# A change to a kernel

A Trainium2 kernel in raw Bass. Each change is traced through the code before it is run; then its result is given, and at the end why.

## The inputs

From the reference program:

~~~python
kernel_name = 'mk_flamingo_gated_d1_seqx_r8_04e664'
~~~

The reference program's inputs, by name, type and shape:

~~~text
x: float32 [32, 64, 512]
ctx_1024: float32 [32, 64, 128]
g_xattn: float32 [1]
g_ffn: float32 [1]
L0_xattn_Wq: float32 [64, 64]
L0_xattn_Wk: float32 [64, 64]
L0_xattn_Wv: float32 [64, 64]
L0_xattn_Wskip: float32 [64, 64]
L0_ffn_A: float32 [64, 16, 512]
L0_ffn_B: float32 [64, 512, 16]
L0_ffn_Wr: float32 [64, 512]
~~~

## The kernel

This version passes the check below. Parts that the changes do not touch are left out, as marked.

~~~python
from contextlib import ExitStack
import concourse.bass as bass
from concourse import mybir
F32 = mybir.dt.float32
F32R = mybir.dt.float32r
ALU = mybir.AluOpType
ACT = mybir.ActivationFunctionType
AX_X = mybir.AxisListType.X
P = 128
EPS = 1e-5
REPLACED = -3.0e38
FFN_SCALING = 32.0 / 16
class Tile:
    def __init__(self, number, rounds=None):
        self.number, self.rounds = number, rounds
    def __add__(self, k):
        return Tile(self.number + k, self.rounds)
    @property
    def parity(self):
        return self.number % 2
    def count(self, per_tile, more=0):
        fixed = per_tile * self.number + more
        return fixed if self.rounds is None else self.rounds * (2 * per_tile) + fixed
    def pair_count(self, per_pair, more=0):
        fixed = per_pair * (self.number // 2) + more
        return fixed if self.rounds is None else self.rounds * per_pair + fixed
    def dma_count(self, more=0):
        return self.pair_count(16, 16 * more)
def after(engine, semaphore, value):
    if not isinstance(value, int) or value > 0:
        engine.wait_ge(semaphore, value)
def after_apart(engine, semaphore, value):
    after(engine, semaphore, value)
    engine.nop(nofuse=True)
def flamingo_block(nc, x, ctx, g_xattn, g_ffn, Wq, Wk, Wv, Wskip, A, B, Wr, out):
    batches, C, N = x.shape
    M = ctx.shape[2]
    K, RANK, D = A.shape
    TILES = batches * C // P
    NCH = N // P
    DCH = D // P
    KR = K * RANK
    KCH = KR // P
    RPC = P // K
    TOP = 8
    FIRST_FULL, LAST_FULL = 4, TILES - 2
    PREPARED = 2
    ROUNDS = (LAST_FULL - FIRST_FULL + 1) // 2
    x_t = x.rearrange("(t b) c n -> t (b c) n", b=2)
# ... lines 50 to 53 left out
    with ExitStack() as stack:
        def sb(name, shape, dt=F32):
            return stack.enter_context(nc.sbuf_tensor(name, shape, dt))
        def bank(name):
            return stack.enter_context(nc.psum_tensor(name, [P, 512], F32))
        def sem(name):
            return stack.enter_context(nc.semaphore(name))
# ... lines 61 to 68 left out
        ident = sb("ident", [P, P])
# ... lines 70 to 73 left out
        ws_bd = sb("ws_bd", [P, P])
        ws_hi = sb("ws_hi", [P, P], F32R)
        ws_lo = sb("ws_lo", [P, P], F32R)
        wr_t = sb("wr_t", [P, DCH, K])
        a_hi = sb("a_hi", [P, DCH, KR], F32R)
        a_lo = sb("a_lo", [P, DCH, KR], F32R)
        b_hi = sb("b_hi", [P, KCH, D], F32R)
        b_lo = sb("b_lo", [P, KCH, D], F32R)
        minus_half = sb("minus_half", [P, 1])
# ... lines 83 to 102 left out
        x1_held = [sb(f"x1_held{u}", [P, N]) for u in range(2)]
        stats2 = sb("stats2", [P, 6])
        mean_var2 = sb("mean_var2", [P, 2])
        rstd2 = sb("rstd2", [P, 2])
        xf = sb("xf", [P, N])
        xft = sb("xft", [P, NCH, P])
        xft_hi = sb("xft_hi", [P, NCH, 2 * P], F32R)
        xft_lo = sb("xft_lo", [P, NCH, 2 * P], F32R)
        scores = sb("scores", [P, K])
# ... lines 112 to 118 left out
        gate_rec = sb("gate_rec", [P, 1])
        gates = sb("gates", [P, 2, K])
        gates_t = sb("gates_t", [P, 2 * P])
        hg = sb("hg", [P, 2, 4 * P])
        hgt_hi = sb("hgt_hi", [P, KCH, 2 * P], F32R)
        hgt_lo = sb("hgt_lo", [P, KCH, 2 * P], F32R)
        result = [sb(f"result{u}", [P, N]) for u in range(2)]
        ps_e = [bank("ps_e0"), bank("ps_e1")]
        ps_pt = bank("ps_pt")
        ps_yx = bank("ps_yx")
        ps_gv = bank("ps_gv")
        ps_h = [bank("ps_h0"), bank("ps_h1")]
        ps_out = bank("ps_out")
        ps_result = [ps_h[0], ps_out]
        ps_scores = [ps_out, ps_h[1]]
        ps_gates = [ps_h[1], ps_out]
        v_blocks = "p (q c) -> p q c"
        qk_in = sem("qk_in")
        g_in = sem("g_in")
# ... lines 138 to 147 left out
        zeroed = sem("zeroed")
        qk_t = sem("qk_t")
        vs_t = sem("vs_t")
        wr_transposed = sem("wr_transposed")
        a_t = sem("a_t")
        qk_ready = sem("qk_ready")
        wv_ready = sem("wv_ready")
        ws_ready = sem("ws_ready")
        wr_t_made = sem("wr_t_made")
        a_hi_made = sem("a_hi_made")
        a_lo_made = sem("a_lo_made")
        b_hi_made = sem("b_hi_made")
        b_lo_made = sem("b_lo_made")
# ... lines 161 to 165 left out
        xf_turned = sem("xf_turned")
        scores_made = sem("scores_made")
        gates_turned = sem("gates_turned")
        h_made = sem("h_made")
        out_made = sem("out_made")
# ... lines 171 to 175 left out
        xft_hi_made = sem("xft_hi_made")
        gate_exp_made = sem("gate_exp_made")
        hgt_hi_made = sem("hgt_hi_made")
        held = sem("held")
        ln1_step = sem("ln1_step")
        xn_made = sem("xn_made")
        g_lo_made = sem("g_lo_made")
# ... lines 183 to 186 left out
        x1_made = sem("x1_made")
        ln2_step = sem("ln2_step")
        xf_made = sem("xf_made")
        xft_made = sem("xft_made")
        xft_lo_made = sem("xft_lo_made")
        top_step = sem("top_step")
        gates_t_made = sem("gates_t_made")
        hg_made = sem("hg_made")
        hgt_lo_made = sem("hgt_lo_made")
        result_made = sem("result_made")
        rstd1_step = sem("rstd1_step")
        xn_lo_made = sem("xn_lo_made")
        norm_made = sem("norm_made")
        rstd2_step = sem("rstd2_step")
        def stages(number):
            return (PREPARED <= number + 1 < TILES,) + tuple(0 <= number - back < TILES for back in range(4))
        def steps(engine, step):
# ... lines 204 to 208 left out
            for i in range(FIRST_FULL + 2 * ROUNDS, TILES + 3):
                step(Tile(i), *stages(i))
        def is_step(i, number):
            return i.rounds is None and i.number == number
        a_banks = [ps_h[1], ps_out, ps_h[0]]
        A_GROUPS = 2 * DCH
        b_view = b_raw[:].rearrange("p c (d j r) -> p c j d r", j=KCH, r=RPC)
        def a_group(g):
            return g % DCH, g // DCH
# ... lines 218 to 240 left out
            def step(i, prep, attend, route, second, third):
                o = i + -3
                if attend and (i.rounds is not None or i.number + 2 < TILES):
                    after(sp, v_made, i.count(1, 1))
                    t2 = (i + 2).count(1)
                    sp.dma_start(ct[i.parity][:], ctx_t[t2]).then_inc(ctx_in[i.parity], 16)
                if third:
                    after(sp, result_made, o.count(1, 1))
                    sp.dma_start(out_t[o.count(1)], result[o.parity][:]).then_inc(stored, 16)
                if attend and (i.rounds is not None or i.number + 2 < TILES):
                    after(sp, x1_made, i.count(1, 1))
                    sp.dma_start(xt[i.parity][:], x_t[t2]).then_inc(x_in[i.parity], 16)
# ... lines 253 to 261 left out
            def split_b(c):
                pool.wait_ge(b_hi_made, c + 1)
                nc.gpsimd.tensor_tensor(b_lo[:, :, c * P:(c + 1) * P], b_view[:, c, :, :, 0],
                                        b_hi[:, :, c * P:(c + 1) * P].bitcast(F32), ALU.subtract).then_inc(b_lo_made, 1)
# ... lines 266 to 270 left out
            def split_xn(p):
                after(pool, xn_hi_made, p.count(1, 1))
                nc.gpsimd.tensor_tensor(xn_lo[p.parity][:], xn[:], xn_hi[p.parity][:].bitcast(F32), ALU.subtract).then_inc(xn_lo_made, 1)
# ... lines 274 to 299 left out
        def _(act):
# ... lines 301 to 304 left out
            def split_a(groups):
                for g in groups:
                    c, half = a_group(g)
                    col = half * 512
                    act.wait_ge(a_t, g + 1)
                    nc.scalar.activation(a_hi[:, c, col:col + 512], a_banks[g % 3][:], ACT.Copy).then_inc(a_hi_made, 1)
            def split_b(c):
                act.wait_ge(b_in[c], 16 * RPC)
                nc.scalar.activation(b_hi[:, :, c * P:(c + 1) * P], b_view[:, c, :, :, 0], ACT.Copy).then_inc(b_hi_made, 1)
            def split_xn(p):
                after(act, xn_made, p.count(1, 1))
                nc.scalar.activation(xn_hi[p.parity][:], xn[:], ACT.Copy).then_inc(xn_hi_made, 1)
            def split_g(p, bank):
                after(act, g_made, p.count(1, 1))
                for b in range(2):
                    g = nc.scalar.activation(g_hi[p.parity][b * C:(b + 1) * C, b, :], bank[b * C:(b + 1) * C, 0:M], ACT.Copy)
                g.then_inc(g_hi_made, 1)
            def split_v(p, bank):
                after(act, v_made, p.count(1, 1))
                nc.scalar.activation(v_hi[p.parity][:].rearrange(v_blocks, c=C)[:, ::3, :],
                                     bank[:, P:2 * P].rearrange(v_blocks, c=C), ACT.Copy).then_inc(v_hi_made, 1)
            act.wait_ge(zeroed, 8)
            split_xn(Tile(0))
            split_g(Tile(0), ps_gv)
            split_g(Tile(1), ps_h[1])
            split_v(Tile(0), ps_out)
            act.wait_ge(wr_transposed, 1)
            nc.scalar.activation(wr_t[:], ps_pt[:, 0:DCH * K].rearrange("p (c k) -> p c k", c=DCH), ACT.Copy).then_inc(wr_t_made, 1)
            split_xn(Tile(1))
            split_v(Tile(1), ps_h[0])
            def step(i, prep, attend, route, second, third):
                f, t, pair = i + -1, i + -2, i + (-2 - i.parity)
                def exps(s):
                    after(act, max_made, i.count(2, s + 1))
                    after(act, norm_made, i.count(2, s - 1))
                    for q in range(4):
                        e = nc.scalar.activation(prob[:, s, q], ps_e[s][:, q * M:(q + 1) * M], ACT.Exp,
                                                 bias=minus_max[:, s, q:q + 1], accum_out=prob_sum[:, s, q:q + 1])
                    e.then_inc(exp_made, 1)
                def high_hg(g):
                    after(act, hg_made, pair.pair_count(4, g + 1))
                    if g == 0:
                        after(act, out_made, pair.count(1))
                    nc.scalar.activation(hgt_hi[:, 2 * g:2 * g + 2, :].rearrange("p j t -> p (j t)"), hg[:, g % 2, :],
                                         ACT.Copy).then_inc(hgt_hi_made, 1)
                def pt_half(s):
                    after(act, pt_made, i.count(2, s + 1))
                    nc.scalar.activation(pt_hi[:, :, s * 256:(s + 1) * 256], ps_pt[:].rearrange("p (b n) -> p b n", b=2), ACT.Copy).then_inc(pt_hi_made, 1)
                def high_xft():
                    after(act, xft_made, f.count(1, 1))
                    after(act, h_made, f.pair_count(4))
                    nc.scalar.activation(xft_hi[:, :, f.parity * P:(f.parity + 1) * P], xft[:], ACT.Copy).then_inc(xft_hi_made, 1)
                odd = i.parity == 1
                if attend:
                    exps(0)
                if odd and third:
                    high_hg(2)
                if route and not odd:
                    high_xft()
                if attend:
                    exps(1)
# ... lines 366 to 371 left out
                if second:
                    after(act, x1_made, t.count(1, 1))
                    after(act, result_made, (i + -4).count(1, 1))
                    nc.scalar.activation(x1_held[i.parity][:], x1[i.parity][:], ACT.Copy).then_inc(held, 1)
                if odd and third:
                    high_hg(3)
                if attend:
                    pt_half(0)
                if route and odd:
                    high_xft()
                if is_step(i, 0):
                    split_a(range(0, 2))
                if route:
# ... lines 385 to 394 left out
                if is_step(i, 1):
                    split_b(2)
                    split_b(3)
                if not odd and second:
                    high_hg(0)
                    high_hg(1)
            steps(act, step)
        @block.vector
        def _(dve):
# ... lines 404 to 411 left out
            def split_a(groups):
                for g in groups:
                    c, half = a_group(g)
                    col = half * 512
                    dve.wait_ge(a_hi_made, g + 1)
                    nc.vector.tensor_tensor(a_lo[:, c, col:col + 512], a_banks[g % 3][:],
                                            a_hi[:, c, col:col + 512].bitcast(F32), ALU.subtract).then_inc(a_lo_made, 1)
            def split_g(p, bank):
                for b in range(2):
                    own = slice(b * C, (b + 1) * C)
                    g = nc.vector.tensor_tensor(g_lo[p.parity][own, b, :], bank[own, 0:M], g_hi[p.parity][own, b, :].bitcast(F32), ALU.subtract)
                g.then_inc(g_lo_made, 1)
            def split_v(p, bank):
                nc.vector.tensor_tensor(v_lo[p.parity][:].rearrange(v_blocks, c=C)[:, ::3, :], bank[:, P:2 * P].rearrange(v_blocks, c=C),
                                        v_hi[p.parity][:].bitcast(F32).rearrange(v_blocks, c=C)[:, ::3, :], ALU.subtract).then_inc(v_lo_made, 1)
            def statistics(p):
                after(dve, x_in[p.parity], p.dma_count(1))
                nc.vector.bn_stats(stats1[:], xt[p.parity][:]).then_inc(ln1_step, 1)
                after_apart(dve, ln1_step, p.count(2, 1))
                nc.vector.bn_aggr(mean_var1[:], stats1[:]).then_inc(ln1_step, 1)
            def normalize(p):
                after(dve, rstd1_step, p.count(2, 2))
                after(dve, ln1_step, p.count(2, 2))
                after(dve, xn_lo_made, p.count(1))
                nc.vector.tensor_scalar(xn[:], xt[p.parity][:], mean_var1[:, 0:1], rstd1[:, 0:1], ALU.subtract, ALU.mult).then_inc(xn_made, 1)
# ... lines 437 to 453 left out
            for b in range(2):
                own = slice(b * C, (b + 1) * C)
                nc.vector.tensor_scalar(ws_bd[own, own], ps_e[1][own, C:2 * C], tanh_g[own, 0:1], None, ALU.mult).then_inc(ws_ready, 1)
            statistics(Tile(1))
            dve.wait_ge(g_hi_made, 2)
            split_g(Tile(1), ps_h[1])
            normalize(Tile(1))
            dve.wait_ge(ws_ready, 2)
            nc.vector.tensor_copy(ws_hi[:], ws_bd[:]).then_inc(ws_ready, 1)
            dve.wait_ge(ws_ready, 3)
            nc.vector.tensor_tensor(ws_lo[:], ws_bd[:], ws_hi[:].bitcast(F32), ALU.subtract).then_inc(ws_ready, 1)
            def rest_of_setup():
                dve.wait_ge(v_hi_made, 1)
                split_v(Tile(0), ps_out)
                dve.wait_ge(v_hi_made, 2)
                split_v(Tile(1), ps_h[0])
            def step(i, prep, attend, route, second, third):
                p, f, o = i + 1, i + -1, i + -3
                pair = i + (-2 - i.parity)
                def multiply(g):
                    after(dve, h_made, pair.pair_count(4, g + 1))
                    after(dve, hgt_lo_made, pair.pair_count(4, g - 1))
                    if g == 0:
                        dve.wait_ge(gates_t_made, pair.count(1, 2))
                    nc.vector.tensor_tensor(hg[:, g % 2, :].rearrange("p (j t) -> p j t", j=2),
                                            ps_h[g % 2][:].rearrange("p (j t) -> p j t", j=2),
                                            gates_t[:].unsqueeze(1).to_broadcast([P, 2, 2 * P]), ALU.mult).then_inc(hg_made, 1)
                def low_hg(g):
                    after(dve, hgt_hi_made, pair.pair_count(4, g + 1))
                    if g == 0:
                        after(dve, out_made, pair.count(1))
                    nc.vector.tensor_tensor(hgt_lo[:, 2 * g:2 * g + 2, :].rearrange("p j t -> p (j t)"), hg[:, g % 2, :],
                                            hgt_hi[:, 2 * g:2 * g + 2, :].rearrange("p j t -> p (j t)").bitcast(F32),
                                            ALU.subtract).then_inc(hgt_lo_made, 1)
                def largest(s):
                    after(dve, e_made, i.count(2, s + 1))
                    nc.vector.tensor_reduce(minus_max[:, s, :], ps_e[s][:].rearrange("p (q m) -> p q m", q=4),
                                            axis=AX_X, op=ALU.max, negate=True).then_inc(max_made, 1)
                def reciprocals(s):
                    after(dve, exp_made, i.count(2, s + 1))
                    nc.vector.reciprocal(prob_rec[:, s, :], prob_sum[:, s, :]).then_inc(rec_made, 1)
                def pt_half(s):
                    after(dve, pt_hi_made, i.count(2, s + 1))
                    half = slice(s * 256, (s + 1) * 256)
                    nc.vector.tensor_tensor(pt_lo[:, :, half], ps_pt[:].rearrange("p (b n) -> p b n", b=2),
                                            pt_hi[:, :, half].bitcast(F32), ALU.subtract).then_inc(pt_lo_made, 1)
                def normalize_x1():
                    after(dve, rstd2_step, f.count(2, 2))
                    after(dve, ln2_step, f.count(2, 2))
                    nc.vector.tensor_scalar(xf[:], x1[f.parity][:], mean_var2[:, 0:1], rstd2[:, 0:1], ALU.subtract, ALU.mult).then_inc(xf_made, 1)
                def copy_xft():
                    after(dve, xf_turned, f.count(1, 1))
                    after(dve, scores_made, f.count(1))
                    after(dve, xft_lo_made, f.count(1))
                    nc.vector.tensor_copy(xft[:].rearrange("p c t -> p (c t)"), ps_yx[:]).then_inc(xft_made, 1)
                def low_xft():
                    after(dve, xft_hi_made, f.count(1, 1))
                    after(dve, h_made, f.pair_count(4))
                    own = slice(f.parity * P, (f.parity + 1) * P)
                    nc.vector.tensor_tensor(xft_lo[:, :, own], xft[:], xft_hi[:, :, own].bitcast(F32), ALU.subtract).then_inc(xft_lo_made, 1)
                def finish():
                    after(dve, out_made, o.count(1, 1))
                    after(dve, held, o.count(1, 1))
                    after(dve, stored, o.count(16))
                    nc.vector.tensor_tensor(result[o.parity][:], ps_result[o.parity][:], x1_held[o.parity][:], ALU.add).then_inc(result_made, 1)
                def top_scores():
                    after(dve, scores_made, f.count(1, 1))
                    nc.vector.tensor_copy(scores[:], ps_scores[f.parity][:, 0:K]).then_inc(top_step, 1)
                    after_apart(dve, top_step, f.count(9, 1))
                    nc.vector.max(top16[:, 0:TOP], scores[:]).then_inc(top_step, 1)
                    after_apart(dve, top_step, f.count(9, 2))
                    nc.vector.match_replace(scores_less8[:], top16[:, 0:TOP], scores[:], REPLACED).then_inc(top_step, 1)
                    after_apart(dve, top_step, f.count(9, 3))
                    nc.vector.max(top16[:, TOP:2 * TOP], scores_less8[:]).then_inc(top_step, 1)
                    nc.vector.tensor_scalar(minus_top[:], top16[:, 0:1], -1.0, None, ALU.mult).then_inc(top_step, 1)
                    after_apart(dve, top_step, f.count(9, 5))
                    nc.vector.match_replace(scores_less16[:], top16[:, TOP:2 * TOP], scores_less8[:], REPLACED).then_inc(top_step, 1)
# ... lines 531 to 547 left out
                    multiply(2)
                if attend:
                    largest(1)
                if route:
                    copy_xft()
                if is_step(i, 0):
                    rest_of_setup()
                if attend:
                    reciprocals(0)
                if odd and third:
                    low_hg(2)
                if is_step(i, 1):
                    split_a(range(6, A_GROUPS))
                if prep:
                    after(dve, v_hi_made, p.count(1, 1))
                    split_g(p, ps_gv)
                    split_v(p, ps_gv)
                    statistics(p)
                if route and not odd:
                    low_xft()
                if attend:
                    reciprocals(1)
                if odd and third:
                    multiply(3)
                if not odd and third:
                    finish()
                if route:
                    top_scores()
                if odd and third:
                    low_hg(3)
                if attend:
                    pt_half(0)
                if route and odd:
                    low_xft()
                if is_step(i, 0):
                    split_a(range(0, 2))
                if route:
                    make_gates()
                if prep:
                    normalize(p)
                if attend:
                    pt_half(1)
                if is_step(i, 0):
                    split_a(range(2, 5))
                if odd and third:
                    finish()
                if route:
                    after(dve, gates_turned, f.count(1, 1))
                    nc.vector.tensor_copy(gates_t[:, f.parity * P:(f.parity + 1) * P], ps_gates[f.parity][:, 0:P]).then_inc(gates_t_made, 1)
                if not odd and second:
                    multiply(0)
                    multiply(1)
# ... lines 600 to 614 left out
        def _(pe):
# ... lines 616 to 632 left out
            def g_product(p, bank):
                after(pe, ctx_in[p.parity], p.dma_count(1))
                nc.tensor.matmul(bank[:, 0:M], qk_bd[:], ct[p.parity][:], start=True, stop=True).then_inc(g_made, 1)
            def v_product(p, bank):
                nc.tensor.matmul(bank[:, P:2 * P], ct[p.parity][:], wv_bd[:], start=True, stop=True).then_inc(v_made, 1)
            pe.wait_ge(qk_ready, 2)
            g_product(Tile(0), ps_gv)
            g_product(Tile(1), ps_h[1])
            pe.wait_ge(wv_ready, 2)
            v_product(Tile(0), ps_out)
            pe.wait_ge(wr_in, 16)
            for c in range(DCH):
                w = nc.tensor.transpose(ps_pt[:, c * K:(c + 1) * K], wr[:, c * P:(c + 1) * P], ident[0:K, 0:K])
            w.then_inc(wr_transposed, 1)
            v_product(Tile(1), ps_h[0])
            pe.wait_ge(zeroed, 11)
            pe.wait_ge(ws_ready, 2)
            def split_product(dst, hi_l, lo_l, hi_r, lo_r, start, stop):
                nc.tensor.matmul(dst, hi_l, hi_r, start=start, stop=False)
                nc.tensor.matmul(dst, hi_l, lo_r, start=False, stop=False)
                return nc.tensor.matmul(dst, lo_l, hi_r, start=False, stop=stop)
            def step(i, prep, attend, route, second, third):
# ... lines 655 to 672 left out
                def xf_transposes():
                    after(pe, xf_made, f.count(1, 1))
                    for c in range(NCH):
                        w = nc.tensor.transpose(ps_yx[:, c * P:(c + 1) * P], xf[:, c * P:(c + 1) * P], ident[:])
                    w.then_inc(xf_turned, 1)
                def score_product():
                    after(pe, xft_made, f.count(1, 1))
                    after(pe, gates_t_made, f.count(1))
                    for c in range(DCH):
                        w = nc.tensor.matmul(ps_scores[f.parity][:, 0:K], xft[:, c], wr_t[:, c], start=c == 0, stop=c == DCH - 1)
                    w.then_inc(scores_made, 1)
                def gate_transpose():
                    after(pe, top_step, f.count(9, 9))
                    if odd and third:
                        after(pe, hg_made, pair.pair_count(4, 4))
                    if not odd:
                        after(pe, result_made, (i + -3).count(1, 1))
                    nc.tensor.transpose(ps_gates[f.parity][:, 0:P], gates[:].rearrange("p r k -> p (r k)"), ident[:]).then_inc(gates_turned, 1)
                def hidden(g):
                    if g == 0:
                        after(pe, xft_lo_made, pair.count(1, 2))
                        after(pe, result_made, pair.count(1, -1))
                    if g == 1:
                        after(pe, top_step, pair.count(9, 10))
                    if g >= 2:
                        after(pe, hg_made, pair.pair_count(4, g - 1))
                    for n in range(2):
                        rows = slice((2 * g + n) * P, (2 * g + n + 1) * P)
                        for c in range(DCH):
                            w = split_product(ps_h[g % 2][:, n * 2 * P:(n + 1) * 2 * P], a_hi[:, c, rows], a_lo[:, c, rows],
                                              xft_hi[:, c], xft_lo[:, c], c == 0, c == DCH - 1)
                    w.then_inc(h_made, 1)
                def out_quarter(pair, n):
                    t, half = n // 2, n % 2
                    after(pe, hgt_lo_made, pair.pair_count(4, 2 * half + 2))
                    if n == 0:
                        after(pe, hg_made, pair.pair_count(4, 3))
                    if n == 2 and route:
                        after(pe, top_step, f.count(9, 1))
                    own = slice(t * P, (t + 1) * P)
                    for j in range(4 * half, 4 * half + 4):
                        w = split_product(ps_result[t][:], hgt_hi[:, j, own], hgt_lo[:, j, own], b_hi[:, j], b_lo[:, j], j == 0, j == KCH - 1)
                    if half == 1:
                        w.then_inc(out_made, 1)
                def large_product(n):
                    if not odd and second:
                        hidden(n)
                    if odd and third:
                        out_quarter(pair, n)
                odd = i.parity == 1
                if attend:
                    after(pe, xn_lo_made, i.count(1, 1))
                    after(pe, g_lo_made, i.count(1, 1))
                    energies(0)
# ... lines 727 to 732 left out
                    after(pe, v_lo_made, p.count(1))
                    g_product(p, ps_gv)
                    v_product(p, ps_gv)
                if is_step(i, 3):
                    pe.wait_ge(b_lo_made, DCH)
                if third:
                    if odd:
                        hidden(3)
                    elif second:
                        out_quarter(pair + -2, 3)
                if route:
                    if is_step(i, 1):
                        pe.wait_ge(a_lo_made, A_GROUPS)
                    score_product()
                if is_step(i, 0):
                    pe.wait_ge(wr_t_made, 1)
                if attend:
                    prob_transposes(0)
                if is_step(i, 0):
                    pe.wait_ge(v_lo_made, 2)
                    a_transposes(range(0, 2))
# ... lines 754 to 758 left out
                    pe.wait_ge(ws_ready, 4)
                large_product(1)
                if route:
                    gate_transpose()
                if attend:
                    after(pe, xft_made, i.count(1))
                    split_product(ps_yx[:], ws_hi[:], ws_lo[:], xn_hi[u][:], xn_lo[u][:], True, False)
                    after(pe, v_lo_made, i.count(1, 1))
                    after(pe, pt_lo_made, i.count(2, 2))
# ... lines 768 to 777 left out
INPUTS = ["x", "ctx_1024", "g_xattn", "g_ffn", "L0_xattn_Wq", "L0_xattn_Wk", "L0_xattn_Wv", "L0_xattn_Wskip",
          "L0_ffn_A", "L0_ffn_B", "L0_ffn_Wr"]
def kernel(**inputs):
# ... lines 781 to 785 left out
    for name in INPUTS:
        a = np.ascontiguousarray(inputs[name])
        arrays[f"in_{name}"] = a
        args.append(nc.dram_tensor(f"in_{name}", a.shape, mybir.dt.from_np(a.dtype), kind="ExternalInput").ap())
    out = nc.dram_tensor("out_x", arrays["in_x"].shape, F32, kind="ExternalOutput").ap()
# ... lines 791 to 794 left out
~~~

## The check

Each version is built for the chip and then run in the instruction-level simulator with its race detector on. The run must end, and the outputs must be finite and agree with the reference within bounds. A version can fail by a data race, a semaphore race, a deadlock, NaN or inf, wrong values, a read of memory that it has not written, or a refusal by the build. The simulator fills memory that was never written with NaN and refuses most reads of bytes that still belong to an earlier tile. The race detector takes semaphore waits and drains, with what follows from them, as order. Queue order serves between TensorE's matmuls and transposes, except in the row-tile case below; on another engine it does not order a compute instruction's write after an earlier compute instruction's read, whatever the distance. It also counts as data races, when nothing orders them, two engines on one PSUM bank and 32-partition quadrant, reads included; two matmuls from different row tiles of one tiling mode into one bank and quadrant; and two Pool instructions in which different Q7 cores both read or both write the same 16 partitions, the cores being counted from each operand's start partition. A wait on an engine's compute instruction covers its earlier compute instructions. Most reads of SBUF or PSUM bytes last written under another tensor's name are refused, padding included.

## Change 1, to the kernel above

~~~diff
--- before.py
+++ after.py
@@ -43,6 +43,8 @@
     KCH = KR // P
     RPC = P // K
     TOP = 8
+    FIRST_ROWS = 2 * P
+    GROUPS = 3
     FIRST_FULL, LAST_FULL = 4, TILES - 2
     PREPARED = 2
     ROUNDS = (LAST_FULL - FIRST_FULL + 1) // 2
@@ -74,9 +76,8 @@
         ws_bd = sb("ws_bd", [P, P])
         ws_hi = sb("ws_hi", [P, P], F32R)
         ws_lo = sb("ws_lo", [P, P], F32R)
-        wr_t = sb("wr_t", [P, DCH, K])
-        a_hi = sb("a_hi", [P, DCH, KR], F32R)
-        a_lo = sb("a_lo", [P, DCH, KR], F32R)
+        a_hi = sb("a_hi", [P, DCH, K + KR], F32R)
+        a_lo = sb("a_lo", [P, DCH, K + KR], F32R)
         b_hi = sb("b_hi", [P, KCH, D], F32R)
         b_lo = sb("b_lo", [P, KCH, D], F32R)
         minus_half = sb("minus_half", [P, 1])
@@ -105,7 +106,6 @@
         mean_var2 = sb("mean_var2", [P, 2])
         rstd2 = sb("rstd2", [P, 2])
         xf = sb("xf", [P, N])
-        xft = sb("xft", [P, NCH, P])
         xft_hi = sb("xft_hi", [P, NCH, 2 * P], F32R)
         xft_lo = sb("xft_lo", [P, NCH, 2 * P], F32R)
         scores = sb("scores", [P, K])
@@ -119,6 +119,7 @@
         gate_rec = sb("gate_rec", [P, 1])
         gates = sb("gates", [P, 2, K])
         gates_t = sb("gates_t", [P, 2 * P])
+        hg_first = sb("hg_first", [P, FIRST_ROWS])
         hg = sb("hg", [P, 2, 4 * P])
         hgt_hi = sb("hgt_hi", [P, KCH, 2 * P], F32R)
         hgt_lo = sb("hgt_lo", [P, KCH, 2 * P], F32R)
@@ -127,11 +128,10 @@
         ps_pt = bank("ps_pt")
         ps_yx = bank("ps_yx")
         ps_gv = bank("ps_gv")
-        ps_h = [bank("ps_h0"), bank("ps_h1")]
+        ps_s = bank("ps_s")
+        ps_h0 = bank("ps_h0")
         ps_out = bank("ps_out")
-        ps_result = [ps_h[0], ps_out]
-        ps_scores = [ps_out, ps_h[1]]
-        ps_gates = [ps_h[1], ps_out]
+        ps_h = [ps_h0, ps_out, ps_h0]
         v_blocks = "p (q c) -> p q c"
         qk_in = sem("qk_in")
         g_in = sem("g_in")
@@ -148,12 +148,13 @@
         zeroed = sem("zeroed")
         qk_t = sem("qk_t")
         vs_t = sem("vs_t")
-        wr_transposed = sem("wr_transposed")
+        wr_t = sem("wr_t")
         a_t = sem("a_t")
         qk_ready = sem("qk_ready")
         wv_ready = sem("wv_ready")
         ws_ready = sem("ws_ready")
-        wr_t_made = sem("wr_t_made")
+        wr_hi_made = sem("wr_hi_made")
+        wr_lo_made = sem("wr_lo_made")
         a_hi_made = sem("a_hi_made")
         a_lo_made = sem("a_lo_made")
         b_hi_made = sem("b_hi_made")
@@ -176,6 +177,7 @@
         xft_hi_made = sem("xft_hi_made")
         gate_exp_made = sem("gate_exp_made")
         hgt_hi_made = sem("hgt_hi_made")
+        first_hi_made = sem("first_hi_made")
         held = sem("held")
         ln1_step = sem("ln1_step")
         xn_made = sem("xn_made")
@@ -187,12 +189,13 @@
         x1_made = sem("x1_made")
         ln2_step = sem("ln2_step")
         xf_made = sem("xf_made")
-        xft_made = sem("xft_made")
         xft_lo_made = sem("xft_lo_made")
         top_step = sem("top_step")
         gates_t_made = sem("gates_t_made")
+        hg_first_made = sem("hg_first_made")
         hg_made = sem("hg_made")
         hgt_lo_made = sem("hgt_lo_made")
+        first_lo_made = sem("first_lo_made")
         result_made = sem("result_made")
         rstd1_step = sem("rstd1_step")
         xn_lo_made = sem("xn_lo_made")
@@ -210,7 +213,7 @@
                 step(Tile(i), *stages(i))
         def is_step(i, number):
             return i.rounds is None and i.number == number
-        a_banks = [ps_h[1], ps_out, ps_h[0]]
+        a_banks = [ps_s, ps_out, ps_h0]
         A_GROUPS = 2 * DCH
         b_view = b_raw[:].rearrange("p c (d j r) -> p c j d r", j=KCH, r=RPC)
         def a_group(g):
@@ -305,7 +308,7 @@
             def split_a(groups):
                 for g in groups:
                     c, half = a_group(g)
-                    col = half * 512
+                    col = K + half * 512
                     act.wait_ge(a_t, g + 1)
                     nc.scalar.activation(a_hi[:, c, col:col + 512], a_banks[g % 3][:], ACT.Copy).then_inc(a_hi_made, 1)
             def split_b(c):
@@ -326,12 +329,12 @@
             act.wait_ge(zeroed, 8)
             split_xn(Tile(0))
             split_g(Tile(0), ps_gv)
-            split_g(Tile(1), ps_h[1])
+            split_g(Tile(1), ps_s)
             split_v(Tile(0), ps_out)
-            act.wait_ge(wr_transposed, 1)
-            nc.scalar.activation(wr_t[:], ps_pt[:, 0:DCH * K].rearrange("p (c k) -> p c k", c=DCH), ACT.Copy).then_inc(wr_t_made, 1)
+            act.wait_ge(wr_t, 1)
+            nc.scalar.activation(a_hi[:, :, 0:K], ps_pt[:, 0:DCH * K].rearrange("p (c k) -> p c k", c=DCH), ACT.Copy).then_inc(wr_hi_made, 1)
             split_xn(Tile(1))
-            split_v(Tile(1), ps_h[0])
+            split_v(Tile(1), ps_h0)
             def step(i, prep, attend, route, second, third):
                 f, t, pair = i + -1, i + -2, i + (-2 - i.parity)
                 def exps(s):
@@ -342,24 +345,30 @@
                                                  bias=minus_max[:, s, q:q + 1], accum_out=prob_sum[:, s, q:q + 1])
                     e.then_inc(exp_made, 1)
                 def high_hg(g):
-                    after(act, hg_made, pair.pair_count(4, g + 1))
+                    after(act, hg_made, pair.pair_count(GROUPS, g + 1))
                     if g == 0:
                         after(act, out_made, pair.count(1))
-                    nc.scalar.activation(hgt_hi[:, 2 * g:2 * g + 2, :].rearrange("p j t -> p (j t)"), hg[:, g % 2, :],
+                    nc.scalar.activation(hgt_hi[:, 2 * g + 2:2 * g + 4, :].rearrange("p j t -> p (j t)"), hg[:, g % 2, :],
                                          ACT.Copy).then_inc(hgt_hi_made, 1)
                 def pt_half(s):
                     after(act, pt_made, i.count(2, s + 1))
                     nc.scalar.activation(pt_hi[:, :, s * 256:(s + 1) * 256], ps_pt[:].rearrange("p (b n) -> p b n", b=2), ACT.Copy).then_inc(pt_hi_made, 1)
                 def high_xft():
-                    after(act, xft_made, f.count(1, 1))
-                    after(act, h_made, f.pair_count(4))
-                    nc.scalar.activation(xft_hi[:, :, f.parity * P:(f.parity + 1) * P], xft[:], ACT.Copy).then_inc(xft_hi_made, 1)
+                    after(act, xf_turned, f.count(1, 1))
+                    after(act, h_made, f.pair_count(GROUPS))
+                    nc.scalar.activation(xft_hi[:, :, f.parity * P:(f.parity + 1) * P],
+                                         ps_yx[:].rearrange("p (c t) -> p c t", c=NCH), ACT.Copy).then_inc(xft_hi_made, 1)
+                def high_first():
+                    after(act, gates_turned, f.count(1, 1))
+                    after(act, out_made, f.count(1, -1))
+                    nc.scalar.activation(hgt_hi[:, 0:2, f.parity * P:(f.parity + 1) * P],
+                                         ps_s[:, P:3 * P].rearrange("p (j t) -> p j t", j=2), ACT.Copy).then_inc(first_hi_made, 1)
                 odd = i.parity == 1
                 if attend:
                     exps(0)
                 if odd and third:
                     high_hg(2)
-                if route and not odd:
+                if route:
                     high_xft()
                 if attend:
                     exps(1)
@@ -373,12 +382,8 @@
                     after(act, x1_made, t.count(1, 1))
                     after(act, result_made, (i + -4).count(1, 1))
                     nc.scalar.activation(x1_held[i.parity][:], x1[i.parity][:], ACT.Copy).then_inc(held, 1)
-                if odd and third:
-                    high_hg(3)
                 if attend:
                     pt_half(0)
-                if route and odd:
-                    high_xft()
                 if is_step(i, 0):
                     split_a(range(0, 2))
                 if route:
@@ -395,6 +400,8 @@
                 if is_step(i, 1):
                     split_b(2)
                     split_b(3)
+                if route:
+                    high_first()
                 if not odd and second:
                     high_hg(0)
                     high_hg(1)
@@ -412,7 +419,7 @@
             def split_a(groups):
                 for g in groups:
                     c, half = a_group(g)
-                    col = half * 512
+                    col = K + half * 512
                     dve.wait_ge(a_hi_made, g + 1)
                     nc.vector.tensor_tensor(a_lo[:, c, col:col + 512], a_banks[g % 3][:],
                                             a_hi[:, c, col:col + 512].bitcast(F32), ALU.subtract).then_inc(a_lo_made, 1)
@@ -456,7 +463,7 @@
                 nc.vector.tensor_scalar(ws_bd[own, own], ps_e[1][own, C:2 * C], tanh_g[own, 0:1], None, ALU.mult).then_inc(ws_ready, 1)
             statistics(Tile(1))
             dve.wait_ge(g_hi_made, 2)
-            split_g(Tile(1), ps_h[1])
+            split_g(Tile(1), ps_s)
             normalize(Tile(1))
             dve.wait_ge(ws_ready, 2)
             nc.vector.tensor_copy(ws_hi[:], ws_bd[:]).then_inc(ws_ready, 1)
@@ -465,25 +472,28 @@
             def rest_of_setup():
                 dve.wait_ge(v_hi_made, 1)
                 split_v(Tile(0), ps_out)
+                dve.wait_ge(wr_hi_made, 1)
+                nc.vector.tensor_tensor(a_lo[:, :, 0:K], ps_pt[:, 0:DCH * K].rearrange("p (c k) -> p c k", c=DCH),
+                                        a_hi[:, :, 0:K].bitcast(F32), ALU.subtract).then_inc(wr_lo_made, 1)
                 dve.wait_ge(v_hi_made, 2)
-                split_v(Tile(1), ps_h[0])
+                split_v(Tile(1), ps_h0)
             def step(i, prep, attend, route, second, third):
                 p, f, o = i + 1, i + -1, i + -3
                 pair = i + (-2 - i.parity)
                 def multiply(g):
-                    after(dve, h_made, pair.pair_count(4, g + 1))
-                    after(dve, hgt_lo_made, pair.pair_count(4, g - 1))
+                    after(dve, h_made, pair.pair_count(GROUPS, g + 1))
+                    after(dve, hgt_lo_made, pair.pair_count(GROUPS, max(g - 1, 0)))
                     if g == 0:
                         dve.wait_ge(gates_t_made, pair.count(1, 2))
                     nc.vector.tensor_tensor(hg[:, g % 2, :].rearrange("p (j t) -> p j t", j=2),
-                                            ps_h[g % 2][:].rearrange("p (j t) -> p j t", j=2),
+                                            ps_h[g][:].rearrange("p (j t) -> p j t", j=2),
                                             gates_t[:].unsqueeze(1).to_broadcast([P, 2, 2 * P]), ALU.mult).then_inc(hg_made, 1)
                 def low_hg(g):
-                    after(dve, hgt_hi_made, pair.pair_count(4, g + 1))
+                    after(dve, hgt_hi_made, pair.pair_count(GROUPS, g + 1))
                     if g == 0:
                         after(dve, out_made, pair.count(1))
-                    nc.vector.tensor_tensor(hgt_lo[:, 2 * g:2 * g + 2, :].rearrange("p j t -> p (j t)"), hg[:, g % 2, :],
-                                            hgt_hi[:, 2 * g:2 * g + 2, :].rearrange("p j t -> p (j t)").bitcast(F32),
+                    nc.vector.tensor_tensor(hgt_lo[:, 2 * g + 2:2 * g + 4, :].rearrange("p j t -> p (j t)"), hg[:, g % 2, :],
+                                            hgt_hi[:, 2 * g + 2:2 * g + 4, :].rearrange("p j t -> p (j t)").bitcast(F32),
                                             ALU.subtract).then_inc(hgt_lo_made, 1)
                 def largest(s):
                     after(dve, e_made, i.count(2, s + 1))
@@ -501,24 +511,29 @@
                     after(dve, rstd2_step, f.count(2, 2))
                     after(dve, ln2_step, f.count(2, 2))
                     nc.vector.tensor_scalar(xf[:], x1[f.parity][:], mean_var2[:, 0:1], rstd2[:, 0:1], ALU.subtract, ALU.mult).then_inc(xf_made, 1)
-                def copy_xft():
-                    after(dve, xf_turned, f.count(1, 1))
-                    after(dve, scores_made, f.count(1))
-                    after(dve, xft_lo_made, f.count(1))
-                    nc.vector.tensor_copy(xft[:].rearrange("p c t -> p (c t)"), ps_yx[:]).then_inc(xft_made, 1)
                 def low_xft():
                     after(dve, xft_hi_made, f.count(1, 1))
-                    after(dve, h_made, f.pair_count(4))
                     own = slice(f.parity * P, (f.parity + 1) * P)
-                    nc.vector.tensor_tensor(xft_lo[:, :, own], xft[:], xft_hi[:, :, own].bitcast(F32), ALU.subtract).then_inc(xft_lo_made, 1)
+                    nc.vector.tensor_tensor(xft_lo[:, :, own], ps_yx[:].rearrange("p (c t) -> p c t", c=NCH),
+                                            xft_hi[:, :, own].bitcast(F32), ALU.subtract).then_inc(xft_lo_made, 1)
+                def multiply_first():
+                    after(dve, top_step, f.count(9, 9))
+                    nc.vector.tensor_tensor(hg_first[:].rearrange("p (r k) -> p r k", k=K),
+                                            ps_s[:, K:K + FIRST_ROWS].rearrange("p (r k) -> p r k", k=K),
+                                            gates[:, 0:1, :].to_broadcast([P, FIRST_ROWS // K, K]), ALU.mult).then_inc(hg_first_made, 1)
+                def low_first():
+                    after(dve, first_hi_made, f.count(1, 1))
+                    own = slice(f.parity * P, (f.parity + 1) * P)
+                    nc.vector.tensor_tensor(hgt_lo[:, 0:2, own], ps_s[:, P:3 * P].rearrange("p (j t) -> p j t", j=2),
+                                            hgt_hi[:, 0:2, own].bitcast(F32), ALU.subtract).then_inc(first_lo_made, 1)
                 def finish():
                     after(dve, out_made, o.count(1, 1))
                     after(dve, held, o.count(1, 1))
                     after(dve, stored, o.count(16))
-                    nc.vector.tensor_tensor(result[o.parity][:], ps_result[o.parity][:], x1_held[o.parity][:], ALU.add).then_inc(result_made, 1)
+                    nc.vector.tensor_tensor(result[o.parity][:], ps_out[:], x1_held[o.parity][:], ALU.add).then_inc(result_made, 1)
                 def top_scores():
                     after(dve, scores_made, f.count(1, 1))
-                    nc.vector.tensor_copy(scores[:], ps_scores[f.parity][:, 0:K]).then_inc(top_step, 1)
+                    nc.vector.tensor_copy(scores[:], ps_s[:, 0:K]).then_inc(top_step, 1)
                     after_apart(dve, top_step, f.count(9, 1))
                     nc.vector.max(top16[:, 0:TOP], scores[:]).then_inc(top_step, 1)
                     after_apart(dve, top_step, f.count(9, 2))
@@ -548,14 +563,14 @@
                     multiply(2)
                 if attend:
                     largest(1)
-                if route:
-                    copy_xft()
                 if is_step(i, 0):
                     rest_of_setup()
                 if attend:
                     reciprocals(0)
                 if odd and third:
                     low_hg(2)
+                if route:
+                    low_xft()
                 if is_step(i, 1):
                     split_a(range(6, A_GROUPS))
                 if prep:
@@ -563,26 +578,19 @@
                     split_g(p, ps_gv)
                     split_v(p, ps_gv)
                     statistics(p)
-                if route and not odd:
-                    low_xft()
                 if attend:
                     reciprocals(1)
-                if odd and third:
-                    multiply(3)
                 if not odd and third:
                     finish()
                 if route:
                     top_scores()
-                if odd and third:
-                    low_hg(3)
                 if attend:
                     pt_half(0)
-                if route and odd:
-                    low_xft()
                 if is_step(i, 0):
                     split_a(range(0, 2))
                 if route:
                     make_gates()
+                    multiply_first()
                 if prep:
                     normalize(p)
                 if attend:
@@ -593,7 +601,8 @@
                     finish()
                 if route:
                     after(dve, gates_turned, f.count(1, 1))
-                    nc.vector.tensor_copy(gates_t[:, f.parity * P:(f.parity + 1) * P], ps_gates[f.parity][:, 0:P]).then_inc(gates_t_made, 1)
+                    nc.vector.tensor_copy(gates_t[:, f.parity * P:(f.parity + 1) * P], ps_s[:, 0:P]).then_inc(gates_t_made, 1)
+                    low_first()
                 if not odd and second:
                     multiply(0)
                     multiply(1)
@@ -637,14 +646,14 @@
                 nc.tensor.matmul(bank[:, P:2 * P], ct[p.parity][:], wv_bd[:], start=True, stop=True).then_inc(v_made, 1)
             pe.wait_ge(qk_ready, 2)
             g_product(Tile(0), ps_gv)
-            g_product(Tile(1), ps_h[1])
+            g_product(Tile(1), ps_s)
             pe.wait_ge(wv_ready, 2)
             v_product(Tile(0), ps_out)
             pe.wait_ge(wr_in, 16)
             for c in range(DCH):
                 w = nc.tensor.transpose(ps_pt[:, c * K:(c + 1) * K], wr[:, c * P:(c + 1) * P], ident[0:K, 0:K])
-            w.then_inc(wr_transposed, 1)
-            v_product(Tile(1), ps_h[0])
+            w.then_inc(wr_t, 1)
+            v_product(Tile(1), ps_h0)
             pe.wait_ge(zeroed, 11)
             pe.wait_ge(ws_ready, 2)
             def split_product(dst, hi_l, lo_l, hi_r, lo_r, start, stop):
@@ -676,50 +685,53 @@
                         w = nc.tensor.transpose(ps_yx[:, c * P:(c + 1) * P], xf[:, c * P:(c + 1) * P], ident[:])
                     w.then_inc(xf_turned, 1)
                 def score_product():
-                    after(pe, xft_made, f.count(1, 1))
-                    after(pe, gates_t_made, f.count(1))
+                    after(pe, first_lo_made, f.count(1))
                     for c in range(DCH):
-                        w = nc.tensor.matmul(ps_scores[f.parity][:, 0:K], xft[:, c], wr_t[:, c], start=c == 0, stop=c == DCH - 1)
+                        nc.tensor.matmul(ps_s[:, 0:K + FIRST_ROWS], xft_hi[:, c, turned], a_hi[:, c, 0:K + FIRST_ROWS], start=c == 0, stop=False)
+                        nc.tensor.matmul(ps_s[:, 0:K + FIRST_ROWS], xft_hi[:, c, turned], a_lo[:, c, 0:K + FIRST_ROWS], start=False, stop=False)
+                    after(pe, xft_lo_made, f.count(1, 1))
+                    for c in range(DCH):
+                        w = nc.tensor.matmul(ps_s[:, 0:K + FIRST_ROWS], xft_lo[:, c, turned], a_hi[:, c, 0:K + FIRST_ROWS], start=False, stop=c == DCH - 1)
                     w.then_inc(scores_made, 1)
-                def gate_transpose():
-                    after(pe, top_step, f.count(9, 9))
-                    if odd and third:
-                        after(pe, hg_made, pair.pair_count(4, 4))
-                    if not odd:
-                        after(pe, result_made, (i + -3).count(1, 1))
-                    nc.tensor.transpose(ps_gates[f.parity][:, 0:P], gates[:].rearrange("p r k -> p (r k)"), ident[:]).then_inc(gates_turned, 1)
+                def gate_transposes():
+                    after(pe, hg_first_made, f.count(1, 1))
+                    nc.tensor.transpose(ps_s[:, 0:P], gates[:].rearrange("p r k -> p (r k)"), ident[:])
+                    for j in range(FIRST_ROWS // P):
+                        w = nc.tensor.transpose(ps_s[:, (j + 1) * P:(j + 2) * P], hg_first[:, j * P:(j + 1) * P], ident[:])
+                    w.then_inc(gates_turned, 1)
                 def hidden(g):
-                    if g == 0:
-                        after(pe, xft_lo_made, pair.count(1, 2))
-                        after(pe, result_made, pair.count(1, -1))
                     if g == 1:
-                        after(pe, top_step, pair.count(9, 10))
-                    if g >= 2:
-                        after(pe, hg_made, pair.pair_count(4, g - 1))
+                        after(pe, result_made, pair.count(1))
+                    else:
+                        after(pe, hg_made, pair.pair_count(GROUPS, g // 2))
                     for n in range(2):
-                        rows = slice((2 * g + n) * P, (2 * g + n + 1) * P)
+                        first = K + FIRST_ROWS + (2 * g + n) * P
                         for c in range(DCH):
-                            w = split_product(ps_h[g % 2][:, n * 2 * P:(n + 1) * 2 * P], a_hi[:, c, rows], a_lo[:, c, rows],
+                            w = split_product(ps_h[g][:, n * 2 * P:(n + 1) * 2 * P], a_hi[:, c, first:first + P], a_lo[:, c, first:first + P],
                                               xft_hi[:, c], xft_lo[:, c], c == 0, c == DCH - 1)
                     w.then_inc(h_made, 1)
                 def out_quarter(pair, n):
                     t, half = n // 2, n % 2
-                    after(pe, hgt_lo_made, pair.pair_count(4, 2 * half + 2))
                     if n == 0:
-                        after(pe, hg_made, pair.pair_count(4, 3))
-                    if n == 2 and route:
-                        after(pe, top_step, f.count(9, 1))
+                        after(pe, first_lo_made, pair.count(1, 2))
+                        after(pe, hgt_lo_made, pair.pair_count(GROUPS, 1))
+                        after(pe, hg_made, pair.pair_count(GROUPS, 2))
+                    if n == 1:
+                        after(pe, hgt_lo_made, pair.pair_count(GROUPS, 3))
+                    if n == 2:
+                        after(pe, result_made, pair.count(1, 1))
                     own = slice(t * P, (t + 1) * P)
                     for j in range(4 * half, 4 * half + 4):
-                        w = split_product(ps_result[t][:], hgt_hi[:, j, own], hgt_lo[:, j, own], b_hi[:, j], b_lo[:, j], j == 0, j == KCH - 1)
+                        w = split_product(ps_out[:], hgt_hi[:, j, own], hgt_lo[:, j, own], b_hi[:, j], b_lo[:, j], j == 0, j == KCH - 1)
                     if half == 1:
                         w.then_inc(out_made, 1)
                 def large_product(n):
                     if not odd and second:
                         hidden(n)
-                    if odd and third:
-                        out_quarter(pair, n)
+                    if odd and third and n != 1:
+                        out_quarter(pair, 1 + n // 2)
                 odd = i.parity == 1
+                turned = slice(f.parity * P, (f.parity + 1) * P)
                 if attend:
                     after(pe, xn_lo_made, i.count(1, 1))
                     after(pe, g_lo_made, i.count(1, 1))
@@ -733,20 +745,22 @@
                     after(pe, v_lo_made, p.count(1))
                     g_product(p, ps_gv)
                     v_product(p, ps_gv)
-                if is_step(i, 3):
-                    pe.wait_ge(b_lo_made, DCH)
                 if third:
+                    if is_step(i, 3):
+                        pe.wait_ge(b_lo_made, DCH)
                     if odd:
-                        hidden(3)
+                        out_quarter(pair, 0)
                     elif second:
                         out_quarter(pair + -2, 3)
                 if route:
                     if is_step(i, 1):
+                        pe.wait_ge(wr_lo_made, 1)
                         pe.wait_ge(a_lo_made, A_GROUPS)
+                    after(pe, xft_hi_made, f.count(1, 1))
                     score_product()
-                if is_step(i, 0):
-                    pe.wait_ge(wr_t_made, 1)
-                if attend:
+                if attend:
+                    if is_step(i, 0):
+                        pe.wait_ge(wr_lo_made, 1)
                     prob_transposes(0)
                 if is_step(i, 0):
                     pe.wait_ge(v_lo_made, 2)
@@ -759,9 +773,9 @@
                     pe.wait_ge(ws_ready, 4)
                 large_product(1)
                 if route:
-                    gate_transpose()
-                if attend:
-                    after(pe, xft_made, i.count(1))
+                    gate_transposes()
+                if attend:
+                    after(pe, xft_lo_made, i.count(1))
                     split_product(ps_yx[:], ws_hi[:], ws_lo[:], xn_hi[u][:], xn_lo[u][:], True, False)
                     after(pe, v_lo_made, i.count(1, 1))
                     after(pe, pt_lo_made, i.count(2, 2))
~~~

### Trace

1. Hunks, in order.
   - `FIRST_ROWS = 256` and `GROUPS = 3` appear.
   - `wr_t` and `xft` go. `a_hi`/`a_lo` widen by `K` columns, and `hg_first` is new.
   - Banks: `ps_s` replaces `ps_h1`, and `ps_h = [ps_h0, ps_out, ps_h0]`.
   - Semaphores: `wr_t`, `wr_hi_made`, `wr_lo_made`, `first_hi_made`, `hg_first_made`, `first_lo_made` come in; `wr_transposed`, `wr_t_made`, `xft_made` go.
   - Setup: the A columns shift by `K`, tile 1 uses `ps_s` and `ps_h0`, and Wr is split into `a_hi`/`a_lo[:, :, 0:K]`.
   - ACT: `high_hg` indices move by 2, `high_xft` reads `ps_yx`, and `high_first` reads `ps_s`.
   - DVE: `copy_xft`, `multiply(3)` and `low_hg(3)` go. `low_xft` reads `ps_yx`; `multiply_first` and `low_first` are new; `finish` and the `gates_t` copy change banks.
   - PE: `score_product` writes 320 columns of `ps_s`. `gate_transposes`, `hidden`, `out_quarter` and the waits on `ps_yx` change.

2. Sizes. The `gates` tile is [P, 2, K] and turns into 128 partitions, so K = 64. Two 512-column halves give KR = 1024, and KCH = 8. N fills one 512-column bank, so NCH = DCH = 4. SBUF per partition: `a_hi` and `a_lo` gain 1024 B each, `hg_first` adds 1024 B, `wr_t` frees 1024 B and `xft` frees 2048 B; the net is 0. Banks: e0, e1, pt, yx, gv, s, h0, out make 8, which fits. A 320-column output takes 1280 B of a 2048 B bank. Three semaphores net are added.

3. Can the wide operands hold unwritten bytes? `a_hi[:, :, 0:K]` is written by the ACT copy after `wr_t`, and the rest by `split_a` at `K + half*512`, which covers 64..1087. `a_lo[:, :, 0:K]` is written in `rest_of_setup` after `wr_hi_made`. At step 1 PE waits `wr_lo_made` ≥ 1 and `a_lo_made` ≥ 8 before `score_product`. `prob_transposes(0)`, which reuses `ps_pt`, waits for `wr_lo_made` at step 0. Covered.

4. Arithmetic of the first 256 rows. `ps_s[:, 64:320]` viewed as (4, 64) is multiplied by `gates[:, 0:1, :]` broadcast to [P, 4, 64], which matches the r-major, k-minor order of `gates_t`. Two 128-column transposes yield j = 0 and 1, which land in `hgt_hi[:, 0:2]`. The remaining groups 0, 1, 2 start at column 320 and fill j = 2..7. All eight j are supplied. `multiply_first` has one PSUM input and one SBUF input, which VectorE allows. Scores now come from hi·hi, hi·lo and lo·hi, the same split as in `split_product`.

5. `ps_yx`. The transposes of f finish at `xf_turned` f+1. ACT `high_xft` reads the bank after that and increments `xft_hi_made`. DVE `low_xft` waits `xft_hi_made` f+1 and reads next. PE's next product into `ps_yx` waits `xft_lo_made` ≥ i, which is f+1. One engine at a time.

6. Is overwriting `ps_s` at the next tile safe? `score_product` waits `first_lo_made` ≥ f. `low_first` of tile f-1 waited for `first_hi_made`, so ACT's read is done, and DVE's copy into `gates_t` precedes `low_first` on the same engine. At i = 1, f = 0 and the wait is void, but `a_lo_made` ≥ 8 closes the setup use. Then `top_scores` waits `scores_made`, and `gate_transposes` waits `hg_first_made` f+1, after both DVE readers of the score product. This handover holds.

7. After the gate transposes, who reads `ps_s`? The DVE lines are `after(dve, gates_turned, f.count(1, 1))`, then `nc.vector.tensor_copy(gates_t[...], ps_s[:, 0:P])`. The ACT lines are `after(act, gates_turned, f.count(1, 1))`, `after(act, out_made, f.count(1, -1))`, then a copy of `ps_s[:, P:3 * P]`. Both cover all 128 partitions of one bank, in different columns. Does anything put one behind the other?
   - At i = 1, f = 0: both wait `gates_turned` ≥ 1. ACT's `out_made` threshold is -1, which `after` skips.
   - At a middle step i = 6, f = 5: both wait `gates_turned` ≥ 6, and ACT also waits `out_made` ≥ 4. `out_made` is PE's and says nothing of this DVE copy.
   - At the last routing step the pattern is the same.

   The DVE copy increments `gates_t_made`, but `high_first` does not wait for it. ACT increments `first_hi_made`, but only `low_first`, issued after the copy, waits for it.

8. Could an earlier ACT wait supply the order indirectly? It would have to wait on something that comes after the DVE copy of the same tile. The printed ACT waits before `high_first` in the step are on `max_made`, `norm_made`, `hg_made` of an earlier group, `xf_turned`, `pt_made`, `x1_made`, `result_made` and the `b_in` setup; none follows that copy. In the other direction, the DVE copy's earlier waits stop at `gates_turned` and at ACT increments issued before `high_first`. Part of ACT's step and of `make_gates` is left out, but those lines are unchanged, and the printed lines carry no link.

   The Trainium skill's PSUM page says that two engines reading one bank and quadrant at once collide, ScalarE-read with VectorE-read included and at disjoint columns too. The check counts it as a data race, reads included. This suspicion stands: the copy of `ps_s[:, 0:P]` and the copy of `ps_s[:, P:3P]` are unordered.

9. Could a hang come first?
   - Even step: `hidden(1)` waits `result_made` ≥ i-2, met by `finish` of tile i-3, whose product is `out_quarter(pair + -2, 3)` earlier on PE. `hidden(2)` waits `multiply(0)`, which needs group 0 and `gates_t`, both issued before it.
   - Odd step: quarter 0 needs `multiply(1)` and `first_lo_made` from the previous step. Quarter 1 runs at product 0 and needs `low_hg(2)`, early on DVE. Quarter 2 needs `finish` of the first tile, which follows quarter 1.
   - `high_first` needs `out_made` ≥ f-1: at odd i that is quarter 1 of tile i-3, done at product 0; at even i it is quarter 3.

   No cycle shows in the printed lines.

10. Reuse of `gates_t` and `hgt`. The odd-step write of `gates_t[:, 0:P]` follows `gates_turned`, which follows quarter 1, which waited `hgt_lo_made` group 3 and hence `multiply(2)`. `hgt_hi[:, 0:2, own]` is guarded by `out_made`, and `low_first` inherits that through `first_hi_made`. Both are ordered.

11. Weighing. Sizes, initialisation, arithmetic and the wait cycle all hold. The one fault is the pair of `ps_s` reads by ACT and DVE, both released by the same `gates_turned` value, met at step 1 and on every routed tile. The forecast is a PSUM bank conflict reported as a data race, first met on tile 0.

Verdict before the run: it fails with a data race (chance of passing: 5 in 100).

### Result

The version failed with a data race.

~~~text
PsumBankConflict: PSUM bank conflict (core 0): DVE READ(ps_s) and the earlier Activation READ(ps_s) both use PSUM bank 5, partitions 0-31, and nothing orders them: the earlier instruction is Activation instruction #51 and engine DVE is only synchronized with Activation instructions through #48.
Prior Instruction I-416 : ACT Activation wait:S[gates_turned]>=1 out=[dt.float32r@hgt_hi_set:[[2048, 128], [256, 2], [1, 128]]] in=[dt.float32@ps_s_set+128:[[512, 128], [1, 256]], 0, 1, 0] func=ActivationFunctionType.Copy  update:S[first_hi_made]++1
Current Instruction I-858 : DVE TensorCopy wait:S[gates_turned]>=1 out=[dt.float32@gates_t_set:[[256, 128], [1, 128]]] in=[dt.float32@ps_s_set:[[512, 128], [1, 128]]]  update:S[gates_t_made]++1
~~~

## Trying a fix

Step 7 found this: I-416 is `high_first` on ACT, reading `ps_s` from column 128, and I-858 is the DVE copy into `gates_t`. Both wait only `gates_turned` >= 1, and DVE is synchronized through ACT #48, short of #51. `high_first` has to wait for `gates_t_made`.

~~~diff
--- before.py
+++ after.py
@@ -362,4 +362,5 @@
                     after(act, gates_turned, f.count(1, 1))
                     after(act, out_made, f.count(1, -1))
+                    after(act, gates_t_made, f.count(1, 1))
                     nc.scalar.activation(hgt_hi[:, 0:2, f.parity * P:(f.parity + 1) * P],
                                          ps_s[:, P:3 * P].rearrange("p (j t) -> p j t", j=2), ACT.Copy).then_inc(first_hi_made, 1)
~~~

The copy of tile f raises `gates_t_made` to f+1, so ACT reads `ps_s` only after it, and `low_first` already follows ACT through `first_hi_made`. The copy needs no `high_first` of its own tile, so no wait cycle shows, though likely only, since some ACT and DVE lines are left out. No space or increment is added. A later bank handover that this failure hid is the main remaining risk; the printed ones look ordered. Chance of passing: 87 in 100.

The patched version passed the check.

The pass confirms that waiting for `gates_t_made` orders the two `ps_s` reads on every routed tile and that no hang or hidden second fault shows in simulation; the patched version was not run on a chip. The patch cures the fault and keeps the whole change. It also places `high_first` behind what DVE issues before its copy, `finish` on odd steps included. The forecast's doubt about a wait cycle was a guess at left-out lines.

## Why change 1 failed

The check states the rule, and the skill's PSUM page agrees: two engines that use one bank and quadrant with nothing to order them conflict, reads and disjoint columns included. Before the change DVE alone read the turned gates from their bank, so no second engine read it after the same increment.

A chip would be harmed when the reads overlap: that page measured the error, and mostly wrong data, for a ScalarE read against a VectorE read. This kernel on a chip: not run.

The trace in hindsight. Step 7 decided it. Step 8 is false in its list "The printed ACT waits before `high_first` in the step are on": it omits `h_made`, which `high_xft` awaits. That is PE's count for earlier pairs and does not follow this copy, so the conclusion holds.

The SBUF net of 0 and the three added semaphores recount correctly. Step 9's order around `hidden(2)` and quarters 1 and 2 rested on left-out calls of `large_product`. The failing run stopped at the conflict and settles no deadlock; the patched version's pass shows no hang in simulation with those PE waits. Step 8's doubt about an unseen link is settled by the message's synchronization bound.

To carry over. When a change packs several results into the same bank and 32-partition quadrant of PSUM and lets ACT and DVE read them after the same semaphore value, check that one engine's read is ordered after the other's, by a wait of its own or through a chain of waits, since disjoint columns and read-only access do not separate them.
